# A change to a kernel

A Trainium2 kernel in raw Bass. Each change is traced through the code before it is run; then its result is given, and at the end why.

## The inputs

From the reference program:

~~~python
kernel_name = 'mk_gnn_resnorm_d1_gnn_r8_97a9ef'
~~~

The reference program's inputs, by name, type and shape:

~~~text
x: float32 [6250, 128]
src: int32 [206250]
dst: int32 [206250]
edge_type_6: int32 [206250]
node_type_3: int32 [6250]
L0_gnn_Wk: float32 [2, 3, 128, 128]
L0_gnn_Wq: float32 [2, 3, 128, 128]
L0_gnn_Wv: float32 [2, 3, 128, 128]
L0_gnn_Wa: float32 [2, 3, 128, 128]
L0_gnn_pri: float32 [2, 8, 6]
L0_gnn_Watt: float32 [2, 8, 6, 16, 16]
L0_gnn_Wmsg: float32 [2, 8, 6, 16, 16]
L0_gnn_skip: float32 [2, 3]
~~~

## The kernel

This version passes the check below. Parts that the changes do not touch are left out, as marked.

~~~python
from contextlib import ExitStack
import concourse.bass as bass
from concourse import mybir
ALU = mybir.AluOpType
ACT = mybir.ActivationFunctionType
F32 = mybir.dt.float32
BF16 = mybir.dt.bfloat16
I32 = mybir.dt.int32
X_AXIS = mybir.AxisListType.X
P = 128
N, D, H = 6250, 128, 8
HD = D // H
NT, ET, L = 3, 6, 2
E = 206250
EPS = 1e-5
BIG = 2.0 ** 100
TE = P
CT = P // H
QT = 4
NQ = CT // QT
NCH = -(-E // (TE * CT))
TILES = NCH * CT
NG = -(-TILES // P)
FULL = E // TE
REST = E - FULL * TE
GL = TILES - (NG - 1) * P
NPAD = 6400
NB = 256
# ... lines 29 to 32 left out
M_A, M_C, M_D, M_AM, M_CM, M_DM, M_W = 0, 129, 257, 385, 513, 641, 770
R_A, R_C, R_CR, R_AR, R_W = 0, 16, 32, 48, 128
STEPS = [
    "run_max_fwd", "run_max", "max_edges", "max_carry", "max_left", "max_right_in", "max_right_top",
    "max_right", "max_carry_on", "max_pick", "max_picked", "max_first", "max_all", "shifted",
    "alpha_arg", "run_sum_fwd", "run_sum", "sum_edges", "sum_carry_in", "sum_carry", "sum_left",
    "sum_right_in", "sum_right_top", "sum_right", "sum_pick", "sum_picked", "sum_first", "sum_all",
# ... lines 40 to 46 stand in the diff
class Chunk:
    def __init__(self, l, c, par, half):
        self.c, self.par, self.half = c, par, half
        self.all = l * NCH + c
        self.use = l * ((NCH + 1 - par) // 2) + half
    def quarters(self, q):
        return self.all * NQ + (q + 1)
def wait(eng, sem, value):
    if not (isinstance(value, int) and value <= 0):
# ... lines 56 to 77 stand in the diff
        def sb(name, shape, dt=F32, ctx=kept):
            return ctx.enter_context(nc.sbuf_tensor(name, shape, dt))
        def sem(name):
            return kept.enter_context(nc.semaphore(name))
# ... lines 82 to 88 stand in the diff
        ramp = sb("ramp", [P, TE])
        tile_sel = sb("tile_sel", [P, CT])
# ... lines 91 to 98 stand in the diff
        node_sems["table_out"] = [sem(f"table_out_{i}") for i in range(2)]
        edge_sems = edge_semaphores(sem)
        out_sems = {n: sem(n) for n in (
            "wa_in", "neg_exp", "gates", "wa_scaled", "h_masked", "mixed", "x_new", "x_rows", "rows_t",
            "resid", "stats", "aggr", "root", "norm_step", "normed", "stored")}
# ... lines 104 to 113 stand in the diff
        et_i = sb("et_i", [P, NG, TE], I32, ctx)
# ... lines 115 to 120 stand in the diff
        last_i = sb("last_i", [NCH, CT + 1], I32, ctx)
        goes_on = sb("goes_on", [NCH, CT], F32, ctx)
# ... lines 123 to 127 left out
        ntype_in = sem("ntype_in")
# ... lines 129 to 131 left out
        ident_step = sem("ident_step")
        consts = sem("consts")
        prep = sem("prep")
        turned = sem("turned")
        put = sem("put")
# ... lines 137 to 142 stand in the diff
            @block.sync
            def _(sp):
# ... lines 145 to 147 left out
                g = (NG - 1) * P
                for tile, a in ((dst_i, dst), (src_i, src), (et_i, etype)):
# ... lines 150 to 156 stand in the diff
                sp.wait_ge(dst_padded, 32)
                with nc.allow_non_contiguous_dma(reason="one node of each tile, once"):
# ... lines 159 to 161 left out
                    sp.dma_start(last_i[1:NCH, 0:1], by_chunk[0:NCH - 1, CT - 1:CT, TE - 1]).then_inc(ends_in, 16)
                    sp.dma_start(windows[0:1, :], dst_pad[:, 0:1].rearrange("t a -> a t")).then_inc(windows_in, 16)
# ... lines 164 to 173 stand in the diff
                pool.memset(dst_i[:, :, :], N).then_inc(filled, 1)
                pool.memset(src_i[:, :, :], 0).then_inc(filled, 1)
                pool.memset(et_i[:, :, :], 0).then_inc(filled, 1)
                pool.memset(last_i[:, :], -1).then_inc(filled, 1)
# ... lines 178 to 184 stand in the diff
                pool.affine_select(out=v, in_=v, compare_op=ALU.not_equal, fill=1.0, base=0,
                                   pattern=[[0, CT], [-1, H]], channel_multiplier=1).then_inc(consts, 1)
# ... lines 187 to 196 stand in the diff
                dve.wait_ge(consts, 1)
                v.tensor_reduce(tile_sel[:, :], ident[:, :].rearrange("p (t h) -> p t h", h=H), X_AXIS, ALU.add).then_inc(sels, 1)
# ... lines 199 to 202 left out
                dve.wait_ge(prep, 1)
                first = dst_f[:, :, 0:1].to_broadcast([P, NG, TE])
# ... lines 205 to 210 stand in the diff
                v.tensor_tensor(masks[:, :, M_AM + 1:M_AM + TE], dst_f[:, :, 1:TE], dst_f[:, :, 0:TE - 1], ALU.is_equal).then_inc(prep, 1)
                v.tensor_tensor(masks[:, :, M_CM:M_CM + TE], d, first, ALU.is_equal).then_inc(prep, 1)
# ... lines 213 to 229 left out
            def _(pe):
                pe.wait_ge(consts, 1)
                pe.wait_ge(x_loaded, 32)
                for g in range(NT_GROUPS):
                    if g >= 2:
                        pe.wait_ge(put, g - 1)
                    for k, b in enumerate(range(g * 4, min(g * 4 + 4, XT))):
                        n = P if b < XT - 1 else XR
                        last = nc.tensor.transpose(banks[g % 2][:, k * P:k * P + n], x_in[0:n, b, :], ident[0:n, 0:n])
# ... lines 239 to 261 left out
def tables(nc, l, s, banks, x_t, acc, ntype_b, Wk, Wq, Wv, pri, Watt, Wmsg, table, queries):
    HALF = ET // 2 * D
    with ExitStack() as ctx:
        def sb(name, shape, dt=F32):
            return ctx.enter_context(nc.sbuf_tensor(f"tab_{name}_{l}", shape, dt))
# ... lines 267 to 277 left out
        with nc.Block() as block:
# ... lines 279 to 366 left out
            def _(act):
                a = nc.scalar
                def block_of(b, reuse):
# ... lines 370 to 377 left out
                    for i in range(2):
                        for hf in range(2):
# ... lines 380 to 382 left out
                            a.activation(rows[:, i, 3 * hf:3 * hf + 3, 0, :], tab_ps[hf][:, 0:HALF].rearrange("p (t f) -> p t f", f=D), ACT.Copy).then_inc(s["evac_act"], 1)
                block_of(0, l > 0)
# ... lines 385 to 414 stand in the diff
        picked = [sb(f"picked{i}", [P, 2, CT]) for i in range(2)]
        cols = [sb(f"cols{i}", [P, 2]) for i in range(2)]
        state = [sb(f"state{i}", [H, CT + 1]) for i in range(2)]
        right = [sb(f"right{i}", [H, CT]) for i in range(2)]
        sides = [sb(f"sides{i}", [H, 2, CT]) for i in range(2)]
# ... lines 420 to 431 stand in the diff
        def pe_stat(ch, name):
            return ch.all * K_PE + (PE_STEPS.index(name) + 1)
        def act_stat(ch, name):
            return ch.all * K_ACT + (ACT_STEPS.index(name) + 1)
        def old(ch):
            if isinstance(ch.c, int) and ch.c < 2:
                return None
            return Chunk(l, ch.c - 2, ch.par, ch.half - 1)
        with nc.Block() as block:
# ... lines 441 to 457 stand in the diff
                            sp.wait_ge(s["q_spread"], was.quarters(q))
                        sp.load(regs, windows[0:1, bass.ds(ch.c * CT + q * QT, QT)])
                        for k in range(QT):
                            w = sp.snap(regs[k], min_val=0, max_val=N)
                            sp.dma_start(qw[p][:, q * QT + k, :], queries[bass.ds(w, TE), :]).then_inc(s["queries_in"][p][q], 16)
# ... lines 463 to 469 stand in the diff
                    pool.wait_ge(s["ix_in"][p], (ch.use + 1) * 16)
                    pool.nop(nofuse=True)
                    for q in range(NQ):
                        if was:
                            pool.wait_ge(s["messages"], was.quarters(q))
                            pool.nop(nofuse=True)
                        for j in range(q * QT, (q + 1) * QT):
                            pool.indirect_dma_start(kv[p][:, j, :], None, table[:, :],
                                                    bass.IndirectOffsetOnAxis(ap=ix[p][:, j:j + 1], axis=0)).then_inc(s["rows_in"][p][q], 16)
                over_chunks(pool, l, body)
            @block.scalar
            def _(act):
                a = nc.scalar
                def build(ch, q):
                    if q == 0:
                        act.wait_ge(s["ix_in"][ch.par], (ch.use + 1) * 16)
                    was = old(ch)
                    if was:
                        act.wait_ge(s["summed"], was.quarters(q))
                    rel = ix[ch.par][:, CT:2 * CT].bitcast(F32)
                    wait(act, s["onehot"], ch.quarters(q) - 2)
                    for k in range(QT):
                        j = q * QT + k
                        last = a.activation(dist[q % 2][:, k, :], ramp[:, :], ACT.Abs, bias=rel[:, j:j + 1], scale=-1.0)
# ... lines 494 to 601 stand in the diff
                v = nc.vector
                regs = [dve.alloc_register(f"dve_window_{l}_{k}") for k in range(QT)]
# ... lines 604 to 649 stand in the diff
                    v.tensor_tensor(ends[0][:, :, :], W["max_b"][:, 0:TE:TE - 1].unsqueeze(2).to_broadcast([P, 2, CT]),
# ... lines 651 to 660 stand in the diff
                    v.tensor_tensor_scan(rev(sides[0][:, 1, :], CT), rev(t, CT, R_AR), rev(right[0], CT), -BIG, ALU.add, ALU.max).then_inc(s["stat_steps"], 1)
# ... lines 662 to 668 stand in the diff
                    v.scalar_tensor_tensor(W["max_1"][:, :], m[:, M_C:M_C + TE], cols[0][:, 0:1], W["max_b"][:, :], ALU.add, ALU.max).then_inc(s["stat_steps"], 1)
# ... lines 670 to 676 stand in the diff
                    v.tensor_tensor_scan(W["sum_f"][:, :], m[:, M_AM:M_AM + TE], W["ea"][:, :], 0.0, ALU.mult, ALU.add).then_inc(s["stat_steps"], 1)
                    own("run_sum_fwd")
                    v.tensor_tensor_scan(rev(W["sum_b"]), rev(m, TE, M_A + 1), rev(W["sum_f"]), 0.0, ALU.add, ALU.max).then_inc(s["stat_steps"], 1)
                    own("run_sum")
                    v.tensor_tensor(ends[1][:, :, :], W["sum_b"][:, 0:TE:TE - 1].unsqueeze(2).to_broadcast([P, 2, CT]),
                                    tile_sel[:, :].unsqueeze(1).to_broadcast([P, 2, CT]), ALU.mult).then_inc(s["stat_steps"], 1)
                    v.tensor_tensor(state[1][:, 0:1], state[1][:, 0:1], alpha[:, :], ALU.mult).then_inc(s["stat_steps"], 1)
# ... lines 684 to 700 stand in the diff
                    v.scalar_tensor_tensor(W["sum_1"][:, :], m[:, M_CM:M_CM + TE], cols[1][:, 0:1], W["sum_b"][:, :], ALU.mult, ALU.add).then_inc(s["stat_steps"], 1)
                    own("sum_first")
# ... lines 703 to 706 left out
                    v.tensor_tensor(W["wts"][:, :], W["ea"][:, :], W["inv"][:, :], ALU.mult).then_inc(s["stat_steps"], 1)
                    v.tensor_tensor(factor[:, :], state[1][:, 0:1], W["inv"][0:H, 0:1], ALU.mult).then_inc(s["stat_steps"], 1)
# ... lines 709 to 749 stand in the diff
    with ExitStack() as ctx:
        def sb(name, shape, dt=F32):
            return ctx.enter_context(nc.sbuf_tensor(f"out_{name}_{l}", shape, dt))
# ... lines 753 to 763 left out
        stats = sb("stats", [P, 6])
# ... lines 765 to 771 left out
        with nc.Block() as block:
            @block.sync
            def _(sp):
# ... lines 775 to 909 left out
~~~

## The check

Each version is built for the chip and then run in the instruction-level simulator with its race detector on. The run must end, and the outputs must be finite and agree with the reference within bounds. A version can fail by a data race, a semaphore race, a deadlock, NaN or inf, wrong values, a read of memory that it has not written, or a refusal by the build. The simulator fills memory that was never written with NaN and refuses most reads of bytes that still belong to an earlier tile. The race detector takes semaphore waits and drains, with what follows from them, as order. Queue order serves between TensorE's matmuls and transposes, except in the row-tile case below; on another engine it does not order a compute instruction's write after an earlier compute instruction's read, whatever the distance. It also counts as data races, when nothing orders them, two engines on one PSUM bank and 32-partition quadrant, reads included; two matmuls from different row tiles of one tiling mode into one bank and quadrant; and two Pool instructions in which different Q7 cores both read or both write the same 16 partitions, the cores being counted from each operand's start partition. A wait on an engine's compute instruction covers its earlier compute instructions. Most reads of SBUF or PSUM bytes last written under another tensor's name are refused, padding included.

## Change 1, to the kernel above

~~~diff
--- before.py
+++ after.py
@@ -40,7 +40,7 @@
     "sum_inverse", "weights", "acc_factor",
 ]
 K_DVE = len(STEPS)
-PE_STEPS = ["scores_t", "max_rows", "max_cols", "sum_rows", "sum_cols", "factor_cols", "weights_e"]
+PE_STEPS = ["max_rows", "max_cols", "sum_rows", "sum_cols", "factor_cols", "weights_e"]
 K_PE = len(PE_STEPS)
 ACT_STEPS = ["alpha", "exps", "weights_sb"]
 K_ACT = len(ACT_STEPS)
@@ -56,22 +56,24 @@
         eng.wait_ge(sem, value)
 def over_chunks(eng, l, body):
     def at(c):
-        return Chunk(l, c, c % 2, c // 2)
-    pairs = (NCH - 3) // 2
+        return Chunk(l, c, c % 2, c // 2) if 0 <= c < NCH else None
+    def step(c):
+        body(at(c), at(c - 1), at(c - 2), at(c + 1))
+    pairs = (NCH - 4) // 2
     assert NCH % 2 == 1
-    body(at(0), None, at(1))
-    body(at(1), at(0), at(2))
+    for c in range(3):
+        step(c)
     with eng.Fori(0, pairs) as i:
-        one = Chunk(l, i * 2 + 2, 0, i + 1)
-        two = Chunk(l, i * 2 + 3, 1, i + 1)
-        body(one, Chunk(l, i * 2 + 1, 1, i), two)
-        body(two, one, Chunk(l, i * 2 + 4, 0, i + 2))
-    body(at(NCH - 1), at(NCH - 2), None)
-    body(None, at(NCH - 1), None)
+        c = [Chunk(l, i * 2 + k, k % 2, i + k // 2) for k in range(6)]
+        body(c[3], c[2], c[1], c[4])
+        body(c[4], c[3], c[2], c[5])
+    for c in range(2 * pairs + 3, NCH + 2):
+        step(c)
 def hgt_kernel(nc, x, src, dst, etype, ntype, Wk, Wq, Wv, Wa, pri, Watt, Wmsg, skip, out):
     table = nc.dram_tensor("kv_table", [NPAD * ET, ROW], F32).ap()
     queries = nc.dram_tensor("queries", [NPAD, D], F32).ap()
     dst_pad = nc.dram_tensor("dst_pad", [TILES, TE], I32).ap()
+    places = nc.dram_tensor("places", [TILES, TE], BF16).ap()
     edge_masks = nc.dram_tensor("edge_masks", [TILES, M_W], BF16).ap()
     tile_masks = nc.dram_tensor("tile_masks", [NCH, R_W], F32).ap()
     with ExitStack() as kept:
@@ -82,7 +84,7 @@
         banks = [kept.enter_context(nc.psum_tensor(f"bank{i}", [P, 512], F32)) for i in range(8)]
         x_t = sb("x_t", [P, NPAD])
         acc = sb("acc", [P, NPAD])
-        ntype_b = sb("ntype_b", [P, NPAD], I32)
+        ntype_b = sb("ntype_b", [P, NPAD], BF16)
         edge_ix = sb("edge_ix", [P, NCH, 2 * CT], I32)
         windows = sb("windows", [1, TILES], I32)
         ident = sb("ident", [P, P])
@@ -91,8 +93,11 @@
         head_sel = sb("head_sel", [P, H])
         head_rep = sb("head_rep", [H, P])
         head_exp = sb("head_exp", [H, P])
+        head_sum = sb("head_sum", [P, 2 * P - H])
+        lane = sb("lane", [P, 1])
         prepare(nc, sb, sem, banks, x, src, dst, etype, ntype, x_t, ntype_b, edge_ix, windows, ident,
-                ramp, tile_sel, head_sel, head_rep, head_exp, dst_pad, edge_masks, tile_masks)
+                ramp, tile_sel, head_sel, head_rep, head_exp, head_sum, lane, dst_pad, places, edge_masks,
+                tile_masks)
         node_sems = {n: sem(n) for n in (
             "w_in", "bd_zero", "bd_scaled", "masked", "tables_kv", "kvq_done", "kv_sb", "q_sb", "tables_mm", "evac_act",
             "evac_dve", "query_out", "acc_zero")}
@@ -104,10 +109,10 @@
         for l in range(L):
             tables(nc, l, node_sems, banks, x_t, acc, ntype_b, Wk, Wq, Wv, pri, Watt, Wmsg, table, queries)
             edges(nc, l, edge_sems, banks, acc, edge_ix, windows, ident, ramp, tile_sel, head_sel,
-                  head_rep, head_exp, table, queries, edge_masks, tile_masks)
+                  head_rep, head_exp, head_sum, lane, table, queries, places, edge_masks, tile_masks)
             node_out(nc, l, out_sems, banks, x_t, acc, ntype_b, ident, Wa, skip, x, out)
 def prepare(nc, sb, sem, banks, x, src, dst, etype, ntype, x_t, ntype_b, edge_ix, windows, ident, ramp,
-            tile_sel, head_sel, head_rep, head_exp, dst_pad, edge_masks, tile_masks):
+            tile_sel, head_sel, head_rep, head_exp, head_sum, lane, dst_pad, places, edge_masks, tile_masks):
     with ExitStack() as ctx:
         dst_i = sb("dst_i", [P, NG, TE], I32, ctx)
         src_i = sb("src_i", [P, NG, TE], I32, ctx)
@@ -115,6 +120,8 @@
         dst_f = sb("dst_f", [P, NG, TE], F32, ctx)
         row_f = sb("row_f", [P, NG, TE], F32, ctx)
         rel_f = sb("rel_f", [P, NG, TE], F32, ctx)
+        rel_h = sb("rel_h", [P, NG, TE], BF16, ctx)
+        ntype_i = sb("ntype_i", [P, N], I32, ctx)
         masks = sb("masks", [P, NG, M_W], BF16, ctx)
         x_in = sb("x_in", [P, XT, D], F32, ctx)
         first_i = sb("first_i", [NCH, CT], I32, ctx)
@@ -137,6 +144,7 @@
         rows_made = sem("rows_made")
         masks_out = sem("masks_out")
         sels = sem("sels")
+        places_made = sem("places_made")
         def tiles_view(a, g0, g1):
             return a[g0 * P * TE:g1 * P * TE].rearrange("(g p e) -> p g e", p=P, e=TE)
         with nc.Block() as block:
@@ -150,7 +158,7 @@
                     sp.dma_start(tile[:, 0:NG - 1, :], tiles_view(a, 0, NG - 1)).then_inc(edges_in, 16)
                     sp.dma_start(tile[0:FULL - g, NG - 1, :], a[g * TE:FULL * TE].rearrange("(p e) -> p e", e=TE)).then_inc(edges_in, 16)
                     sp.dma_start(tile[FULL - g:FULL - g + 1, NG - 1, 0:REST], a[FULL * TE:E].rearrange("(p e) -> p e", p=1)).then_inc(edges_in, 16)
-                sp.dma_start(ntype_b[:, 0:N], ntype.rearrange("(a n) -> a n", a=1).to_broadcast([P, N])).then_inc(ntype_in, 16)
+                sp.dma_start(ntype_i[:, :], ntype.rearrange("(a n) -> a n", a=1).to_broadcast([P, N])).then_inc(ntype_in, 16)
                 sp.wait_ge(edges_in, 16 * 9)
                 sp.dma_start(dst_pad[0:g, :].rearrange("(g p) e -> p g e", p=P), dst_i[:, 0:NG - 1, :]).then_inc(dst_padded, 16)
                 sp.dma_start(dst_pad[g:TILES, :], dst_i[0:GL, NG - 1, :]).then_inc(dst_padded, 16)
@@ -164,10 +172,12 @@
                 sp.wait_ge(prep, 15)
                 sp.dma_start(edge_masks[0:g, :].rearrange("(g p) m -> p g m", p=P), masks[:, 0:NG - 1, :]).then_inc(masks_out, 16)
                 sp.dma_start(edge_masks[g:TILES, :], masks[0:GL, NG - 1, :]).then_inc(masks_out, 16)
+                sp.wait_ge(places_made, 1)
+                sp.dma_start(places[0:g, :].rearrange("(g p) m -> p g m", p=P), rel_h[:, 0:NG - 1, :]).then_inc(masks_out, 16)
+                sp.dma_start(places[g:TILES, :], rel_h[0:GL, NG - 1, :]).then_inc(masks_out, 16)
                 sp.wait_ge(rows_made, 9)
                 sp.dma_start(tile_masks[:, :], rowm[:, :]).then_inc(masks_out, 16)
-                sp.wait_ge(masks_out, 48)
-                sp.wait_ge(ntype_in, 16)
+                sp.wait_ge(masks_out, 80)
                 sp.wait_ge(windows_in, 16)
             @block.gpsimd
             def _(pool):
@@ -178,7 +188,10 @@
                 pool.memset(ident[:, :], 0.0).then_inc(ident_step, 1)
                 pool.memset(head_rep[:, :], 0.0).then_inc(ident_step, 1)
                 pool.memset(head_exp[:, :], 0.0).then_inc(ident_step, 1)
-                pool.wait_ge(ident_step, 3)
+                pool.memset(head_sum[:, :], 0.0).then_inc(ident_step, 1)
+                pool.wait_ge(ident_step, 4)
+                mid = head_sum[:, P - H:P]
+                pool.memset(mid, 1.0).then_inc(ident_step, 1)
                 pool.affine_select(out=ident[:, :], in_=ident[:, :], compare_op=ALU.not_equal, fill=1.0,
                                    base=0, pattern=[[-1, P]], channel_multiplier=1).then_inc(consts, 1)
                 v = head_rep[:, :].rearrange("p (t h) -> p t h", h=H)
@@ -187,10 +200,18 @@
                 v = head_exp[:, :].rearrange("p (h d) -> p h d", h=H)
                 pool.affine_select(out=v, in_=v, compare_op=ALU.not_equal, fill=1.0, base=0,
                                    pattern=[[-1, H], [0, HD]], channel_multiplier=1).then_inc(consts, 1)
+                pool.wait_ge(ident_step, 5)
+                pool.affine_select(out=mid, in_=mid, compare_op=ALU.is_ge, fill=0.0, base=0,
+                                   pattern=[[-HD, H]], channel_multiplier=1).then_inc(ident_step, 1)
+                pool.wait_ge(ident_step, 6)
+                pool.affine_select(out=mid, in_=mid, compare_op=ALU.is_ge, fill=0.0, base=HD - 1,
+                                   pattern=[[HD, H]], channel_multiplier=-1).then_inc(ident_step, 1)
+                pool.iota(lane[:, :], [[0, 1]], base=0, channel_multiplier=-1,
+                          allow_small_or_imprecise_dtypes=True).then_inc(ident_step, 1)
                 pool.iota(ramp[:, :], [[1, TE]], base=0, channel_multiplier=0,
                           allow_small_or_imprecise_dtypes=True).then_inc(consts, 1)
                 pool.memset(x_t[:, N:NPAD], 0.0).then_inc(consts, 1)
-                pool.memset(ntype_b[:, N:NPAD], 0).then_inc(consts, 1)
+                pool.memset(ntype_b[:, N:NPAD], 0.0).then_inc(consts, 1)
             @block.vector
             def _(dve):
                 v = nc.vector
@@ -205,6 +226,10 @@
                 last = dst_f[:, :, TE - 1:TE].to_broadcast([P, NG, TE])
                 d = dst_f[:, :, :]
                 v.tensor_tensor(rel_f[:, :, :], d, first, ALU.subtract).then_inc(prep, 1)
+                dve.wait_ge(prep, 3)
+                v.tensor_copy(rel_h[:, :, :], rel_f[:, :, :]).then_inc(places_made, 1)
+                dve.wait_ge(ntype_in, 16)
+                v.tensor_copy(ntype_b[:, 0:N], ntype_i[:, :]).then_inc(places_made, 1)
                 v.memset(masks[:, :, M_A:M_A + TE + 1], -BIG).then_inc(prep, 1)
                 v.memset(masks[:, :, M_AM:M_AM + 1], 0.0).then_inc(prep, 1)
                 v.memset(masks[:, :, M_DM + TE:M_W], 0.0).then_inc(prep, 1)
@@ -385,30 +410,33 @@
                 with act.Fori(1, NBLK) as b:
                     block_of(b, True)
 def edge_semaphores(sem):
-    one = ["onehot_dist", "onehot", "onehot_t", "onehot_t_sb", "q_spread", "products", "scores", "messages",
+    one = ["onehot_dist", "onehot", "spread_dist", "spread_made", "q_spread", "q_spread_sb", "keys_t", "products",
+           "scores", "messages",
            "summed", "added", "stat_steps", "pe_steps", "act_steps", "carry_init"]
     s = {n: sem(n) for n in one}
-    for n in ("ix_in", "masks_in"):
+    for n in ("ix_in", "masks_in", "places_in"):
         s[n] = [sem(f"{n}_{p}") for p in range(2)]
     for n in ("rows_in", "queries_in"):
         s[n] = [[sem(f"{n}_{p}_{q}") for q in range(NQ)] for p in range(2)]
     return s
 def edges(nc, l, s, banks, acc, edge_ix, windows, ident, ramp, tile_sel, head_sel, head_rep, head_exp,
-          table, queries, edge_masks, tile_masks):
+          head_sum, lane, table, queries, places, edge_masks, tile_masks):
     with ExitStack() as ctx:
         def sb(name, shape, dt=F32):
             return ctx.enter_context(nc.sbuf_tensor(f"edge_{name}_{l}", shape, dt))
         ix = [sb(f"ix{p}", [P, 2 * CT], I32) for p in range(2)]
         em = [sb(f"em{p}", [P, M_W], BF16) for p in range(2)]
         tm = [sb(f"tm{p}", [H, R_W]) for p in range(2)]
+        pl = [sb(f"pl{p}", [P, CT * TE], BF16) for p in range(2)]
         kv = [sb(f"kv{p}", [P, CT, ROW]) for p in range(2)]
         qw = [sb(f"qw{p}", [P, CT, D]) for p in range(2)]
         onehot = [sb(f"onehot{p}", [P, CT, TE]) for p in range(2)]
-        dist = [sb(f"dist{i}", [P, QT, TE]) for i in range(2)]
-        onehot_t = [sb(f"onehot_t{p}", [P, QT, TE]) for p in range(2)]
-        prod = sb("prod", [P, QT, D])
-        msg = [sb(f"msg{p}", [P, QT, D]) for p in range(2)]
-        scores = sb("scores", [P, P])
+        dist = [sb(f"dist{i}", [P, QT, TE], BF16) for i in range(2)]
+        spread = [sb(f"spread{i}", [P, QT, TE]) for i in range(2)]
+        dist_s = [sb(f"dist_s{i}", [P, QT * TE], BF16) for i in range(2)]
+        qe = [sb(f"qe{i}", [P, QT * TE]) for i in range(2)]
+        prod = [sb(f"prod{i}", [P, QT * TE]) for i in range(2)]
+        msg = sb("msg", [P, CT, D])
         wave = {n: sb(n, [P, TE]) for n in ("max_f", "max_b", "max_1", "max_2", "shift", "ea", "sum_f", "sum_b", "sum_1", "sum_2", "inv", "wts")}
         wts_e = sb("wts_e", [P, P])
         ends = [sb(f"ends{i}", [P, 2, CT]) for i in range(2)]
@@ -420,12 +448,17 @@
         alpha_arg = sb("alpha_arg", [H, 1])
         alpha = sb("alpha", [H, 1])
         factor = sb("factor", [H, 1])
-        st_ps, qe_ps, ag_ps = banks[0:2], banks[2:4], banks[4:6]
-        scores_t = banks[6][:, 0:P]
-        wts_ps = banks[6][:, P:2 * P]
-        rows_ps = [banks[7][0:H, 64 * i:64 * i + 2 * CT] for i in range(2)]
-        cols_ps = [banks[7][:, 128 + 64 * i:128 + 64 * i + 2 * CT] for i in range(2)]
-        factor_ps = banks[7][:, 256:257]
+        kt_ps, qe_ps, ag_ps, chunk_ps = banks[0:2], banks[2:4], banks[4:6], banks[6:8]
+        def scores_t(ch):
+            return chunk_ps[ch.par][:, 0:P]
+        def wts_ps(ch):
+            return chunk_ps[ch.par][:, P:2 * P]
+        def rows_ps(ch, i):
+            return chunk_ps[ch.par][0:H, 2 * P + 32 * i:2 * P + 32 * i + 2 * CT]
+        def cols_ps(ch, i):
+            return chunk_ps[ch.par][:, 2 * P + 64 + 32 * i:2 * P + 64 + 32 * i + 2 * CT]
+        def factor_ps(ch):
+            return chunk_ps[ch.par][:, 3 * P:3 * P + 1]
         K_ADD = CT + 1
         def stat(ch, name):
             return ch.all * K_DVE + (STEPS.index(name) + 1)
@@ -441,17 +474,20 @@
             @block.sync
             def _(sp):
                 regs = [sp.alloc_register(f"sp_window_{l}_{k}") for k in range(QT)]
-                def body(ch, prev, nxt):
+                def body(ch, prev, older, nxt):
                     if ch is None:
                         return
                     p, was = ch.par, old(ch)
                     if was:
-                        sp.wait_ge(s["products"], was.quarters(NQ - 1))
+                        sp.wait_ge(s["keys_t"], was.quarters(NQ - 1))
                         sp.wait_ge(s["onehot"], was.quarters(NQ - 1))
                     sp.dma_start(ix[p][:, :], edge_ix[:, bass.ds(ch.c, 1), :].rearrange("p a k -> p (a k)")).then_inc(s["ix_in"][p], 16)
                     if was:
                         sp.wait_ge(s["stat_steps"], stat(was, STEPS[-1]))
                     sp.dma_start(em[p][:, :], edge_masks[bass.ds(ch.c * CT, CT), :].rearrange("t (a m) -> t a m", a=1).to_broadcast([CT, H, M_W])).then_inc(s["masks_in"][p], 16)
+                    if was:
+                        sp.wait_ge(s["spread_made"], was.quarters(NQ - 1))
+                    sp.dma_start(pl[p][:, :], places[bass.ds(ch.c * CT, CT), :].rearrange("(a t) e -> a (t e)", a=1).to_broadcast([P, CT * TE])).then_inc(s["places_in"][p], 16)
                     sp.dma_start(tm[p][:, :], tile_masks[bass.ds(ch.c, 1), :].to_broadcast([H, R_W])).then_inc(s["masks_in"][p], 16)
                     for q in range(NQ):
                         if was:
@@ -463,7 +499,7 @@
                 over_chunks(sp, l, body)
             @block.gpsimd
             def _(pool):
-                def body(ch, prev, nxt):
+                def body(ch, prev, older, nxt):
                     if ch is None:
                         return
                     p, was = ch.par, old(ch)
@@ -494,108 +530,126 @@
                     last.then_inc(s["onehot_dist"], 1)
                     act.wait_ge(s["onehot_dist"], ch.quarters(q))
                     a.activation(onehot[ch.par][:, q * QT:(q + 1) * QT, :], dist[q % 2][:, :, :], ACT.Relu, bias=1.0, scale=-1.0).then_inc(s["onehot"], 1)
-                def turned(ch, q, first):
-                    act.wait_ge(s["onehot_t"], ch.quarters(q))
+                def build_spread(ch, q, first):
+                    if q == 0:
+                        act.wait_ge(s["places_in"][ch.par], (ch.use + 1) * 16)
+                    wait(act, s["spread_made"], ch.quarters(q) - 2)
+                    a.activation(dist_s[q % 2][:, :], pl[ch.par][:, q * QT * TE:(q + 1) * QT * TE], ACT.Abs, bias=lane[:, 0:1]).then_inc(s["spread_dist"], 1)
+                    act.wait_ge(s["spread_dist"], ch.quarters(q))
                     if not first:
-                        act.wait_ge(s["q_spread"], ch.quarters(q - 2))
-                    a.activation(onehot_t[q % 2][:, :, :], st_ps[q % 2][:, :].rearrange("p (k n) -> p k n", k=QT), ACT.Copy).then_inc(s["onehot_t_sb"], 1)
-                def body(ch, prev, nxt):
-                    if ch and not prev:
-                        for q in range(3):
-                            build(ch, q)
-                        turned(ch, 0, True)
-                        turned(ch, 1, True)
-                    if ch:
-                        turned(ch, 2, False)
-                        build(ch, 3)
+                        act.wait_ge(s["q_spread"], ch.quarters(q) - 2)
+                    a.activation(spread[q % 2][:, :, :].rearrange("p k e -> p (k e)"), dist_s[q % 2][:, :], ACT.Relu, bias=1.0, scale=-1.0).then_inc(s["spread_made"], 1)
+                def query_out(ch, q, first):
+                    act.wait_ge(s["q_spread"], ch.quarters(q))
+                    if not first:
+                        act.wait_ge(s["products"], ch.quarters(q) - 2)
+                    a.activation(qe[q % 2][:, :], qe_ps[q % 2][:, :], ACT.Copy).then_inc(s["q_spread_sb"], 1)
+                def body(ch, prev, older, nxt):
+                    first = prev is None and older is None
+                    if ch and first:
+                        build_spread(ch, 0, True)
+                        build_spread(ch, 1, True)
+                    if prev:
+                        build(prev, 0)
+                        build(prev, 1)
+                    if ch:
+                        query_out(ch, 0, first)
+                        query_out(ch, 1, first)
+                        build_spread(ch, 2, False)
                     if prev:
                         act.wait_ge(s["stat_steps"], stat(prev, "alpha_arg"))
                         a.activation(alpha[:, :], alpha_arg[:, :], ACT.Exp).then_inc(s["act_steps"], 1)
                         a.activation(wave["ea"][:, :], wave["shift"][:, :], ACT.Exp).then_inc(s["act_steps"], 1)
                     if ch:
-                        turned(ch, 3, False)
+                        build_spread(ch, 3, False)
+                    if prev:
+                        build(prev, 2)
+                        build(prev, 3)
+                    if ch:
+                        query_out(ch, 2, False)
                     if prev:
                         act.wait_ge(s["pe_steps"], pe_stat(prev, "weights_e"))
-                        a.activation(wts_e[:, :], wts_ps, ACT.Copy).then_inc(s["act_steps"], 1)
+                        a.activation(wts_e[:, :], wts_ps(prev), ACT.Copy).then_inc(s["act_steps"], 1)
+                    if ch:
+                        query_out(ch, 3, False)
                     if nxt:
-                        build(nxt, 0)
-                        build(nxt, 1)
-                        turned(nxt, 0, False)
-                        build(nxt, 2)
-                        turned(nxt, 1, False)
+                        build_spread(nxt, 0, False)
+                        build_spread(nxt, 1, False)
                 over_chunks(act, l, body)
             @block.tensor
             def _(pe):
                 t_ = nc.tensor
-                def turn(ch, q, first):
-                    pe.wait_ge(s["onehot"], ch.quarters(q))
-                    if not first:
-                        pe.wait_ge(s["onehot_t_sb"], ch.quarters(q - 2))
-                    for k in range(QT):
-                        last = t_.transpose(st_ps[q % 2][:, k * TE:(k + 1) * TE], onehot[ch.par][:, q * QT + k, :], ident[:, :])
-                    last.then_inc(s["onehot_t"], 1)
-                def spread(ch, q, first):
-                    pe.wait_ge(s["onehot_t_sb"], ch.quarters(q))
+                def spread_queries(ch, q, first):
+                    pe.wait_ge(s["spread_made"], ch.quarters(q))
                     pe.wait_ge(s["queries_in"][ch.par][q], (ch.use + 1) * (16 * QT))
                     if not first:
-                        pe.wait_ge(s["products"], ch.quarters(q - 2))
+                        pe.wait_ge(s["q_spread_sb"], ch.quarters(q) - 2)
                     for k in range(QT):
-                        last = t_.matmul(qe_ps[q % 2][:, k * D:(k + 1) * D], onehot_t[q % 2][:, k, :], qw[ch.par][:, q * QT + k, :], start=True, stop=True)
+                        last = t_.matmul(qe_ps[q % 2][:, k * TE:(k + 1) * TE], qw[ch.par][:, q * QT + k, :], spread[q % 2][:, k, :], start=True, stop=True)
                     last.then_inc(s["q_spread"], 1)
+                def turn_keys(ch, q, first):
+                    pe.wait_ge(s["rows_in"][ch.par][q], (ch.use + 1) * (16 * QT))
+                    if not first:
+                        pe.wait_ge(s["products"], ch.quarters(q) - 2)
+                    for k in range(QT):
+                        last = t_.transpose(kt_ps[q % 2][:, k * TE:(k + 1) * TE], kv[ch.par][:, q * QT + k, 0:D], ident[:, :])
+                    last.then_inc(s["keys_t"], 1)
+                def sum_heads(ch, q):
+                    pe.wait_ge(s["products"], ch.quarters(q))
+                    for k in range(QT):
+                        j = q * QT + k
+                        last = t_.matmul(scores_t(ch), head_sum[:, P - H - H * j:2 * P - H - H * j], prod[q % 2][:, k * TE:(k + 1) * TE],
+                                         start=(j == 0), stop=(j == CT - 1))
+                    last.then_inc(s["scores"], 1)
                 def sum_messages(ch, q, first):
                     pe.wait_ge(s["messages"], ch.quarters(q))
+                    pe.wait_ge(s["onehot"], ch.quarters(q))
                     if not first:
                         done = (ch.all * K_ADD + (1 + (q - 1) * QT)) if q >= 2 else ((ch.all - 1) * K_ADD + (1 + (q + NQ - 1) * QT))
                         pe.wait_ge(s["added"], done)
                     for k in range(QT):
-                        last = t_.matmul(ag_ps[q % 2][:, k * TE:(k + 1) * TE], msg[q % 2][:, k, :], onehot[ch.par][:, q * QT + k, :], start=True, stop=True)
+                        last = t_.matmul(ag_ps[q % 2][:, k * TE:(k + 1) * TE], msg[:, q * QT + k, :], onehot[ch.par][:, q * QT + k, :], start=True, stop=True)
                     last.then_inc(s["summed"], 1)
                 def to_rows(ch, i, step):
                     pe.wait_ge(s["stat_steps"], stat(ch, step))
-                    t_.matmul(rows_ps[i], head_sel[:, :], ends[i][:, :, :].rearrange("p a t -> p (a t)"), start=True, stop=True).then_inc(s["pe_steps"], 1)
+                    t_.matmul(rows_ps(ch, i), head_sel[:, :], ends[i][:, :, :].rearrange("p a t -> p (a t)"), start=True, stop=True).then_inc(s["pe_steps"], 1)
                 def to_cols(ch, i, step):
                     pe.wait_ge(s["stat_steps"], stat(ch, step))
-                    t_.matmul(cols_ps[i], head_rep[:, :], sides[i][:, :, :].rearrange("p a t -> p (a t)"), start=True, stop=True).then_inc(s["pe_steps"], 1)
-                def body(ch, prev, nxt):
-                    alone = prev is None
-                    tail = ch is None
-                    start = alone
-                    if ch and alone:
-                        turn(ch, 0, True)
-                        turn(ch, 1, True)
-                        spread(ch, 0, True)
-                    if prev:
-                        pe.wait_ge(s["scores"], prev.quarters(NQ - 1))
-                        t_.transpose(scores_t, scores[:, :], ident[:, :]).then_inc(s["pe_steps"], 1)
-                    if ch:
-                        turn(ch, 2, False)
-                        spread(ch, 1, alone)
+                    t_.matmul(cols_ps(ch, i), head_rep[:, :], sides[i][:, :, :].rearrange("p a t -> p (a t)"), start=True, stop=True).then_inc(s["pe_steps"], 1)
+                def body(ch, prev, older, nxt):
+                    first = prev is None and older is None
+                    begun = older is not None and isinstance(older.c, int) and older.c == 0
+                    if older:
+                        sum_messages(older, 0, begun)
+                        sum_messages(older, 1, begun)
                     if prev:
                         to_rows(prev, 0, "max_edges")
                         to_cols(prev, 0, "max_right")
-                    if ch:
-                        turn(ch, 3, False)
-                        spread(ch, 2, False)
+                    if older:
+                        sum_messages(older, 2, False)
+                        sum_messages(older, 3, False)
+                    if ch:
+                        spread_queries(ch, 0, first)
+                        spread_queries(ch, 1, first)
+                        turn_keys(ch, 0, first)
+                        sum_heads(ch, 0)
                     if prev:
                         to_rows(prev, 1, "sum_edges")
                         to_cols(prev, 1, "sum_right")
+                    if ch:
+                        turn_keys(ch, 1, first)
+                        spread_queries(ch, 2, False)
+                        sum_heads(ch, 1)
+                    if prev:
                         pe.wait_ge(s["stat_steps"], stat(prev, "acc_factor"))
-                        t_.matmul(factor_ps, head_exp[:, :], factor[:, :], start=True, stop=True).then_inc(s["pe_steps"], 1)
-                        t_.transpose(wts_ps, wave["wts"][:, :], ident[:, :]).then_inc(s["pe_steps"], 1)
-                        first = isinstance(prev.c, int) and prev.c == 0
-                        sum_messages(prev, 0, first)
-                        sum_messages(prev, 1, first)
-                    if nxt:
-                        turn(nxt, 0, False)
-                    if ch:
-                        spread(ch, 3, False)
-                    if prev:
-                        sum_messages(prev, 2, False)
-                    if nxt:
-                        turn(nxt, 1, False)
-                        spread(nxt, 0, False)
-                    if prev:
-                        sum_messages(prev, 3, False)
+                        t_.matmul(factor_ps(prev), head_exp[:, :], factor[:, :], start=True, stop=True).then_inc(s["pe_steps"], 1)
+                        t_.transpose(wts_ps(prev), wave["wts"][:, :], ident[:, :]).then_inc(s["pe_steps"], 1)
+                    if ch:
+                        spread_queries(ch, 3, False)
+                        turn_keys(ch, 2, False)
+                        sum_heads(ch, 2)
+                        turn_keys(ch, 3, False)
+                        sum_heads(ch, 3)
                 over_chunks(pe, l, body)
             @block.vector
             def _(dve):
@@ -604,46 +658,46 @@
                 for i in range(2):
                     v.memset(state[i][:, 0:1], -BIG if i == 0 else 0.0).then_inc(s["carry_init"], 1)
                 def product(ch, q):
-                    dve.wait_ge(s["rows_in"][ch.par][q], (ch.use + 1) * (16 * QT))
-                    dve.wait_ge(s["q_spread"], ch.quarters(q))
-                    wait(dve, s["scores"], ch.quarters(q) - 1)
-                    v.tensor_tensor(prod[:, :, :], kv[ch.par][:, q * QT:(q + 1) * QT, 0:D], qe_ps[q % 2][:, :].rearrange("p (k f) -> p k f", k=QT), ALU.mult).then_inc(s["products"], 1)
-                def score(ch, q):
-                    dve.wait_ge(s["products"], ch.quarters(q))
-                    v.tensor_reduce(scores[:, q * QT * H:(q + 1) * QT * H], prod[:, :, :].rearrange("p k (h d) -> p (k h) d", h=H), X_AXIS, ALU.add).then_inc(s["scores"], 1)
+                    dve.wait_ge(s["keys_t"], ch.quarters(q))
+                    dve.wait_ge(s["q_spread_sb"], ch.quarters(q))
+                    wait(dve, s["scores"], ch.quarters(q) - 2)
+                    v.tensor_tensor(prod[q % 2][:, :], kt_ps[q % 2][:, :], qe[q % 2][:, :], ALU.mult).then_inc(s["products"], 1)
                 def message(ch, q):
                     w = wts_e[:, q * QT * H:(q + 1) * QT * H].rearrange("p (k h) -> p k h", h=H).unsqueeze(3).to_broadcast([P, QT, H, HD])
-                    v.tensor_tensor(msg[q % 2][:, :, :].rearrange("p k (h d) -> p k h d", h=H),
+                    was = ch.quarters(q) - NQ
+                    wait(dve, s["summed"], was)
+                    v.tensor_tensor(msg[:, q * QT:(q + 1) * QT, :].rearrange("p k (h d) -> p k h d", h=H),
                                     kv[ch.par][:, q * QT:(q + 1) * QT, D:2 * D].rearrange("p k (h d) -> p k h d", h=H), w, ALU.mult).then_inc(s["messages"], 1)
-                def add(ch, q):
-                    dve.load(regs, windows[0:1, bass.ds(ch.c * CT + q * QT, QT)])
-                    dve.wait_ge(s["summed"], ch.quarters(q))
-                    for k in range(QT):
-                        w = dve.snap(regs[k], min_val=0, max_val=N)
-                        dve.wait_ge(s["added"], ch.all * K_ADD + (1 + q * QT + k))
-                        v.tensor_tensor(acc[:, bass.ds(w, TE)], acc[:, bass.ds(w, TE)], ag_ps[q % 2][:, k * TE:(k + 1) * TE], ALU.add).then_inc(s["added"], 1)
+                def adds(ch):
+                    for q in range(NQ):
+                        dve.load(regs, windows[0:1, bass.ds(ch.c * CT + q * QT, QT)])
+                        at = [dve.snap(r, min_val=0, max_val=N) for r in regs]
+                        dve.wait_ge(s["summed"], ch.quarters(q))
+                        for k in range(QT):
+                            dve.wait_ge(s["added"], ch.all * K_ADD + (1 + q * QT + k))
+                            v.tensor_tensor(acc[:, bass.ds(at[k], TE)], acc[:, bass.ds(at[k], TE)], ag_ps[q % 2][:, k * TE:(k + 1) * TE], ALU.add).then_inc(s["added"], 1)
+                            yield
                 def carried(ch):
                     dve.load(regs[0:1], windows[0:1, bass.ds(ch.c * CT, 1)])
                     w = dve.snap(regs[0], min_val=0, max_val=N)
                     dve.wait_ge(s["pe_steps"], pe_stat(ch, "factor_cols"))
                     if not (isinstance(ch.c, int) and ch.c == 0):
                         dve.wait_ge(s["added"], ch.all * K_ADD)
-                    v.tensor_tensor(acc[:, bass.ds(w, 1)], acc[:, bass.ds(w, 1)], factor_ps, ALU.mult).then_inc(s["added"], 1)
-                def stats(ch):
+                    v.tensor_tensor(acc[:, bass.ds(w, 1)], acc[:, bass.ds(w, 1)], factor_ps(ch), ALU.mult).then_inc(s["added"], 1)
+                def stats(ch, more):
                     m, t = em[ch.par], tm[ch.par]
                     W = wave
                     f = R_W // 2
-                    def step(name, ins, after=None):
-                        ins().then_inc(s["stat_steps"], 1)
                     def own(name):
+                        next(more, None)
                         dve.wait_ge(s["stat_steps"], stat(ch, name))
                     def rev(ap, n=TE, o=0):
                         return ap[:, o + n - 1:(o - 1 if o else None):-1]
-                    fwd_a, bwd_a = m[:, M_A:M_A + TE], m[:, M_A + 1:M_A + TE + 1]
+                    fwd_a = m[:, M_A:M_A + TE]
                     dve.wait_ge(s["carry_init"], ch.all + 2 * (l + 1))
                     dve.wait_ge(s["masks_in"][ch.par], (ch.use + 1) * 32)
-                    dve.wait_ge(s["pe_steps"], pe_stat(ch, "scores_t"))
-                    v.tensor_tensor_scan(W["max_f"][:, :], fwd_a, scores_t, -BIG, ALU.add, ALU.max).then_inc(s["stat_steps"], 1)
+                    dve.wait_ge(s["scores"], ch.quarters(NQ - 1))
+                    v.tensor_tensor_scan(W["max_f"][:, :], fwd_a, scores_t(ch), -BIG, ALU.add, ALU.max).then_inc(s["stat_steps"], 1)
                     own("run_max_fwd")
                     v.tensor_tensor_scan(rev(W["max_b"]), rev(m, TE, M_A + 1), rev(W["max_f"]), -BIG, ALU.add, ALU.max).then_inc(s["stat_steps"], 1)
                     own("run_max")
@@ -651,10 +705,10 @@
                                     tile_sel[:, :].unsqueeze(1).to_broadcast([P, 2, CT]), ALU.mult).then_inc(s["stat_steps"], 1)
                     yield
                     dve.wait_ge(s["pe_steps"], pe_stat(ch, "max_rows"))
-                    v.tensor_tensor_scan(state[0][:, 1:CT + 1], t[:, R_A:R_A + CT], rows_ps[0][:, CT:2 * CT], state[0][:, 0:1], ALU.add, ALU.max).then_inc(s["stat_steps"], 1)
+                    v.tensor_tensor_scan(state[0][:, 1:CT + 1], t[:, R_A:R_A + CT], rows_ps(ch, 0)[:, CT:2 * CT], state[0][:, 0:1], ALU.add, ALU.max).then_inc(s["stat_steps"], 1)
                     own("max_carry")
                     v.tensor_tensor(sides[0][:, 0, :], state[0][:, 0:CT], t[:, R_C:R_C + CT], ALU.add).then_inc(s["stat_steps"], 1)
-                    v.tensor_tensor(right[0][:, :], t[:, R_CR:R_CR + CT], rows_ps[0][:, 1:CT + 1], ALU.add).then_inc(s["stat_steps"], 1)
+                    v.tensor_tensor(right[0][:, :], t[:, R_CR:R_CR + CT], rows_ps(ch, 0)[:, 1:CT + 1], ALU.add).then_inc(s["stat_steps"], 1)
                     own("max_right_in")
                     v.tensor_tensor(right[0][:, :], right[0][:, :], state[0][:, 1:CT + 1], ALU.max).then_inc(s["stat_steps"], 1)
                     own("max_right_top")
@@ -662,7 +716,7 @@
                     v.tensor_copy(state[0][:, 0:1], state[0][:, CT:CT + 1]).then_inc(s["stat_steps"], 1)
                     yield
                     dve.wait_ge(s["pe_steps"], pe_stat(ch, "max_cols"))
-                    v.tensor_tensor(picked[0][:, :, :], cols_ps[0].rearrange("p (a t) -> p a t", a=2), tile_sel[:, :].unsqueeze(1).to_broadcast([P, 2, CT]), ALU.mult).then_inc(s["stat_steps"], 1)
+                    v.tensor_tensor(picked[0][:, :, :], cols_ps(ch, 0).rearrange("p (a t) -> p a t", a=2), tile_sel[:, :].unsqueeze(1).to_broadcast([P, 2, CT]), ALU.mult).then_inc(s["stat_steps"], 1)
                     own("max_pick")
                     v.tensor_reduce(cols[0][:, :], picked[0][:, :, :], X_AXIS, ALU.add).then_inc(s["stat_steps"], 1)
                     own("max_picked")
@@ -670,7 +724,7 @@
                     own("max_first")
                     v.scalar_tensor_tensor(W["max_2"][:, :], m[:, M_D:M_D + TE], cols[0][:, 1:2], W["max_1"][:, :], ALU.add, ALU.max).then_inc(s["stat_steps"], 1)
                     own("max_all")
-                    v.tensor_tensor(W["shift"][:, :], scores_t, W["max_2"][:, :], ALU.subtract).then_inc(s["stat_steps"], 1)
+                    v.tensor_tensor(W["shift"][:, :], scores_t(ch), W["max_2"][:, :], ALU.subtract).then_inc(s["stat_steps"], 1)
                     v.tensor_tensor(alpha_arg[:, :], cols[0][0:H, 0:1], W["max_2"][0:H, 0:1], ALU.subtract).then_inc(s["stat_steps"], 1)
                     yield
                     dve.wait_ge(s["act_steps"], act_stat(ch, "exps"))
@@ -684,17 +738,17 @@
                     yield
                     dve.wait_ge(s["pe_steps"], pe_stat(ch, "sum_rows"))
                     own("sum_carry_in")
-                    v.tensor_tensor_scan(state[1][:, 1:CT + 1], t[:, f + R_A:f + R_A + CT], rows_ps[1][:, CT:2 * CT], state[1][:, 0:1], ALU.mult, ALU.add).then_inc(s["stat_steps"], 1)
+                    v.tensor_tensor_scan(state[1][:, 1:CT + 1], t[:, f + R_A:f + R_A + CT], rows_ps(ch, 1)[:, CT:2 * CT], state[1][:, 0:1], ALU.mult, ALU.add).then_inc(s["stat_steps"], 1)
                     own("sum_carry")
                     v.tensor_tensor(sides[1][:, 0, :], state[1][:, 0:CT], t[:, f + R_C:f + R_C + CT], ALU.mult).then_inc(s["stat_steps"], 1)
-                    v.tensor_tensor(right[1][:, :], t[:, f + R_CR:f + R_CR + CT], rows_ps[1][:, 1:CT + 1], ALU.mult).then_inc(s["stat_steps"], 1)
+                    v.tensor_tensor(right[1][:, :], t[:, f + R_CR:f + R_CR + CT], rows_ps(ch, 1)[:, 1:CT + 1], ALU.mult).then_inc(s["stat_steps"], 1)
                     own("sum_right_in")
                     v.tensor_tensor(right[1][:, :], right[1][:, :], state[1][:, 1:CT + 1], ALU.add).then_inc(s["stat_steps"], 1)
                     own("sum_right_top")
                     v.tensor_tensor_scan(rev(sides[1][:, 1, :], CT), rev(t, CT, f + R_AR), rev(right[1], CT), 0.0, ALU.mult, ALU.max).then_inc(s["stat_steps"], 1)
                     yield
                     dve.wait_ge(s["pe_steps"], pe_stat(ch, "sum_cols"))
-                    v.tensor_tensor(picked[1][:, :, :], cols_ps[1].rearrange("p (a t) -> p a t", a=2), tile_sel[:, :].unsqueeze(1).to_broadcast([P, 2, CT]), ALU.mult).then_inc(s["stat_steps"], 1)
+                    v.tensor_tensor(picked[1][:, :, :], cols_ps(ch, 1).rearrange("p (a t) -> p a t", a=2), tile_sel[:, :].unsqueeze(1).to_broadcast([P, 2, CT]), ALU.mult).then_inc(s["stat_steps"], 1)
                     own("sum_pick")
                     v.tensor_reduce(cols[1][:, :], picked[1][:, :, :], X_AXIS, ALU.add).then_inc(s["stat_steps"], 1)
                     own("sum_picked")
@@ -709,41 +763,33 @@
                     own("acc_factor")
                     v.tensor_copy(state[1][:, 0:1], state[1][:, CT:CT + 1]).then_inc(s["carry_init"], 1)
                     yield
-                def body(ch, prev, nxt):
-                    parts = stats(prev) if prev else iter(range(6))
+                def body(ch, prev, older, nxt):
+                    more = adds(older) if older else iter(())
+                    parts = stats(prev, more) if prev else iter(range(6))
+                    next(parts)
+                    next(parts)
+                    next(parts)
                     if ch:
                         product(ch, 0)
                     next(parts)
-                    if ch:
-                        score(ch, 0)
                     next(parts)
                     if ch:
                         product(ch, 1)
                     next(parts)
-                    if ch:
-                        score(ch, 1)
-                    next(parts)
-                    if ch:
-                        product(ch, 2)
-                    next(parts)
-                    if ch:
-                        score(ch, 2)
-                    next(parts)
+                    for _ in more:
+                        pass
                     if prev:
                         carried(prev)
                         dve.wait_ge(s["act_steps"], act_stat(prev, "weights_sb"))
                         message(prev, 0)
                         message(prev, 1)
-                        add(prev, 0)
+                    if ch:
+                        product(ch, 2)
+                    if prev:
                         message(prev, 2)
-                        add(prev, 1)
+                        message(prev, 3)
                     if ch:
                         product(ch, 3)
-                        score(ch, 3)
-                    if prev:
-                        message(prev, 3)
-                        add(prev, 2)
-                        add(prev, 3)
                 over_chunks(dve, l, body)
 def node_out(nc, l, s, banks, x_t, acc, ntype_b, ident, Wa, skip, x, out):
     last_layer = l == L - 1
~~~

### Trace

1. The diff in order.
- `PE_STEPS` loses "scores_t", so K_PE = 6.
- `over_chunks` becomes a three-stage pipeline (ch, prev, older, nxt).
- New DRAM `places`; `ntype_b` becomes BF16; new `head_sum` [128, 248] and `lane` [128, 1].
- `prepare` gains `rel_h`, `ntype_i`, `places_made`, two DMAs and Pool steps 4 to 7 on `ident_step`.
- `edges` gains `pl`, `spread`, `dist_s`, `qe`, a double `prod` and a whole-chunk `msg`; `dist` becomes BF16.
- PSUM: `kt_ps` takes banks 0-1. Scores, weights, rows, cols and factor move from banks 6 and 7 together into `chunk_ps[ch.par]`.
- ACT, PE and DVE bodies are reordered; `adds` becomes a generator drained inside `own`.

2. Does the loop cover each chunk once? NCH = 101, so `pairs = (NCH - 4) // 2` = 48. Steps 0, 1, 2 come first. Trip i=0 does 3 and 4, trip i=47 does 97 and 98, and the tail does 99 to 102. Chunk 3 gets half i+1 = 1 = 3//2. Step 101 has prev 100 and step 102 has older 100. Every stage sees each chunk once.

3. `prepare`. Is `masks_out` at 80 reachable? Two mask DMAs, two `places` DMAs and `tile_masks` make 5*16 = 80. `dve.wait_ge(prep, 3)` depends on increments in lines left out before `rel_f`; no judgement is possible on those. `rel_h` covers every tile row: 12*128 + 80 = 1616. Pool zeroes `head_sum`, waits 4, writes ones in columns 120:128, waits 5, selects, waits 6, selects. The surviving cells satisfy 16h <= p <= 16h+15. `lane` holds -p. All of it precedes the end of the Block. `ntype_b` gets 0:N from DVE and N:NPAD from Pool, both under its own name.

4. Is BF16 exact enough? The integers that matter lie between 0 and 127, which are exact; larger distances round but stay above 1, so Relu(1 - |d|) still gives 0. `Abs` with `bias=lane` gives |rel - p|, one-hot over nodes. The matmul with `qw` as stationary gives [d, e], the layout that `kt_ps` has after its transposes. These hold.

5. `sum_heads`: j=0 uses columns 120:248 and j=15 uses 0:128, so the indicator falls on output rows 8j to 8j+7, the (tile, head) order used before. Does another start in that bank break the 16-matmul group? In body(ch) the prev matmuls target `chunk_ps[prev.par]`, the other bank. The group closes before ch becomes prev. Closed.

6. Space. The kept tensors are about 86.5 KB and the edge tensors about 111 KB (if ROW = 256), well under 208 KiB. `prepare` adds about 113 KB plus small tensors to the kept ones, near 201 KB of 213 KB. Room remains.

7. Do the engines wait in a circle? DVE runs stages 1 to 3 of prev with adds 0 to 8 of older inside. Add 8 needs summed quarter 2, which PE issues after `to_cols(prev, 0)`, already released by "max_right"; quarter 2 needs four adds, done. Quarter 3 needs eight adds, done by `own("max_first")`. `product(ch, 0)` needs `turn_keys(ch, 0)` and `query_out(ch, 0)`, neither waiting for a later DVE step. `product(ch, 1)` follows "sum_right", after which PE turns keys 1. For `wts_e`, ACT first needs `query_out(ch, 2)`, whose waits are products(ch, 0) and the spread of quarter 2; both are reached. No cycle appears.

8. Buffer reuse. `kv[p]` is refilled after `messages` of chunk ch-2; DVE had earlier waited on `keys_t`, so PE's read and the landing of V are also covered. `qw` waits on `q_spread`. `spread[q%2]` waits on `q_spread` two quarters back, and `dist_s` on `spread_made`. `msg` waits on `summed` one chunk back. `pl` waits on the four `spread_made` of ch-2. Closed.

9. The shared bank between chunks. `sum_heads(ch, 0)` overwrites the bank of ch-2. It waits for `products(ch, 0)`, issued by DVE after `carried(ch-2)` and after its wait on "weights_sb" of ch-2. Both readers are therefore finished.

10. The shared bank within a chunk. `to_rows(prev, 0)` waits for "max_edges", after the DVE read of `scores_t`; DVE waits "max_rows" before reading on. `to_cols` waits "max_right", and DVE then waits "max_cols". `to_rows(prev, 1)` waits "sum_edges", past the "shift" read. These alternate properly.

11. What about the last pair? PE waits "acc_factor", then issues
`t_.matmul(factor_ps(prev), ...).then_inc(s["pe_steps"], 1)` and directly
`t_.transpose(wts_ps(prev), wave["wts"][:, :], ident[:, :])`.
`factor_ps` is column 384 of `chunk_ps[prev.par]` and `wts_ps` is columns 128:256 of the same bank, both on all 128 partitions. DVE's `carried(prev)` waits `pe_stat(ch, "factor_cols")`, the fifth PE step, not the sixth, "weights_e". For chunk 0 of layer 0 that is `pe_steps` >= 5, while the transpose raises it to 6. DVE then reads `factor_ps(ch)` in a `tensor_tensor`.

12. Does another wait order the DVE read against that transpose? Before the read, DVE has waited on `summed` through `adds` and, except for chunk 0, on `added`; neither follows the transpose of prev. `act_stat(prev, "weights_sb")` would cover it, but that wait stands after `carried(prev)`. In the other direction, the transpose needs only "acc_factor", which precedes `carried`. So PE writes and DVE reads one bank and the same quadrants with no order. In the old layout the factor was in bank 7 and the weights in bank 6.

13. A second pair arises there: ACT reads `wts_ps(prev)` after "weights_e" only, which nothing orders with the DVE read of `factor_ps(prev)`. The Trainium skill's PSUM page states that different engines on one bank and quadrant collide even at disjoint columns, reads against reads included.

14. Weighing: arithmetic, loop coverage, buffer reuse and progress hold in the printed lines. The unordered bank access first occurs at body(1), for chunk 0, and is missing its order on every schedule. The forecast is a data race reported on the PSUM bank `chunk_ps[0]`, between the weights transpose (or its ACT copy) and the DVE multiply by the factor.

Verdict before the run: it fails with a data race (chance of passing: 5 in 100).

### Result

The version failed with a data race.

~~~text
PsumBankConflict: PSUM bank conflict (core 0): DVE READ(bank6) and the earlier PE WRITE(bank6) both use PSUM bank 6, partitions 0-31, and nothing orders them: the earlier instruction is PE instruction #657 and engine DVE is only synchronized with PE instructions through #656.
Prior Instruction I-2786 :  PE Matmult out=[dt.float32@bank6_set+128:[[512, 128], [1, 128]]] in=[dt.float32@ident_set:[[128, 128], [1, 128]], dt.float32@edge_wts_0_set:[[128, 128], [1, 128]]] start_tensor_calc=True stop_tensor_calc=True is_transpose=True tile_size=(128, 128) tile_position=(0, 0)  update:S[pe_steps]++1
Current Instruction I-3642 : DVE TensorTensor out=[dt.float32@acc_set:R[DVE_tmp_3645][[6400, 128], [1, 1]]] in=[dt.float32@acc_set:R[DVE_tmp_3645][[6400, 128], [1, 1]], dt.float32@bank6_set+384:[[512, 128], [1, 1]]] op=AluOpType.mult  update:S[added]++1
~~~

## Trying a fix

Steps 11 to 13 found this fault. PE instruction #657 is the transpose of `edge_wts_0` into bank 6 at column 128; the DVE multiply reads column 384 and is synchronized only through #656, the factor matmul. A repair must also order the ACT copy before that read.

~~~diff
--- before.py
+++ after.py
@@ -780,6 +780,6 @@
                         pass
                     if prev:
+                        dve.wait_ge(s["act_steps"], act_stat(prev, "weights_sb"))
                         carried(prev)
-                        dve.wait_ge(s["act_steps"], act_stat(prev, "weights_sb"))
                         message(prev, 0)
                         message(prev, 1)
~~~

"weights_sb" completes after ACT has waited for "weights_e", so the moved wait places both the transpose and the ACT copy before the read of `factor_ps`. No count changes. ACT reaches the copy through `query_out(ch, 2)`, which needs products already issued and nothing from `carried`, so no circle arises. The remaining risk is a fault hidden later, such as the BF16 `ntype_b` in left-out lines of `node_out`; the printed buffer waits look complete. Chance of passing: 86 in 100.

The patched version passed the check.

The pass confirms the cause: with the wait for "weights_sb" before `carried(prev)`, DVE's read of the factor follows both the transpose and the ACT copy. This cures the fault, though the patched version was not run on a chip. The order could also run the other way, so the ACT copy need not come before that read: if PE waited on `added` for the multiply in `carried(prev)` before the transpose, the read would precede both the transpose and the copy. The wait for "factor_cols" inside `carried` is now redundant but harmless. The pass also settles the doubt about BF16 `ntype_b`, which rested on left-out lines, as far as the check goes.

## Why change 1 failed

The deciding rule, two engines on one bank and 32-partition quadrant, disjoint columns and reads included, is in the stated check and the Trainium skill's PSUM page. Before the change, `wts_ps` lay in `banks[6]` and `factor_ps` in `banks[7]`, so no wait between them was needed. By that page a chip would be harmed whenever the accesses overlap: `PSUM_COLLISION` and mostly wrong data in the read.

The trace in hindsight. The forecast was right, by the true cause. Steps 11 and 12 decided it.

Step 1 is false in "Pool steps 4 to 7 on `ident_step`": the `head_sum` memset, the `mid` memset, two selects and the `lane` iota make five increments, 4 to 8. Step 12 is loose for chunk 0 of layer 0, the case that fails first: there `older` is None, so `more` is empty and DVE has not waited on `summed` either; its conclusion stands.

Step 13's second pair, ACT reading `wts_ps` beside DVE reading `factor_ps`, is not named by the message; the patched version orders it too. Step 3 left the `prep` count to lines left out. The pass of the patched version settles, for this check, the doubts about the build, space and progress.

To carry over. When PSUM regions from two banks are moved into one, list every read and write of each region. For every two on one 32-partition quadrant by different engines, or by matmuls from different row tiles of one tiling mode, check that something orders them, one way or the other. A wait for one's own producer does not cover the next matmul into that bank.
